# A change to a kernel

A Trainium2 kernel in raw Bass. Each change is traced through the code before it is run; then its result is given, and at the end why.

## The inputs

From the reference program:

~~~python
kernel_name = 'mk_prb_d1_jaxref_r4_b4ee80'
~~~

The reference program's inputs, by name, type and shape:

~~~text
L0_attn_x: float32 [2, 2048, 256]
L0_attn_Wq: float32 [256, 256]
L0_attn_Wk: float32 [256, 256]
L0_attn_Wv: float32 [256, 256]
L0_attn_Wo: float32 [256, 256]
L0_attn_bo: float32 [256]
L0_ffn_router_w: float32 [8, 256]
L0_ffn_expert_w1: float32 [8, 1024, 256]
L0_ffn_expert_w2: float32 [8, 256, 1024]
~~~

## The kernel

This version passes the check below. Parts that the changes do not touch are left out, as marked.

~~~python
from contextlib import ExitStack
import concourse.bass as bass
from concourse import mybir
ALU = mybir.AluOpType
ACT = mybir.ActivationFunctionType
F32 = mybir.dt.float32
F16 = mybir.dt.float16
I32 = mybir.dt.int32
AX = mybir.AxisListType.X
P = 128
B, SEQ, D = 2, 2048, 256
TOK = B * SEQ
NT = TOK // P
NW = SEQ // P
HEADS, LH, DH = 16, 4, 16
GD = (HEADS - LH) * DH
LD = LH * DH
KC = D // P
E, F, TOPK = 8, 1024, 2
FC = F // P
G = 2 * P
NG = (TOK * TOPK + E * (G - 1)) // G
NB = G // P * NG
PAD = P
BIG = 3.0e38
XS, WS, HS, AS = 256.0, 64.0, 16.0, 64.0
QS = 16.0
UN_XW, UN_AW, UN_HW = 1 / (XS * WS), 1 / (AS * WS), 1 / (HS * WS)
CQ, CK, CR, CV = 0, GD, 2 * GD, 2 * GD + E
NTOKC = CV + D
GA, GB = 128, 64
CTX = GA + 1 + GB + 1
VC = LD + CTX
DS = bass.ds
def block_kernel(nc, x, wq, wk, wv, wo, bo, rwt, w1c, w2c, out):
    with ExitStack() as ctx:
        def sb(name, shape, dt=F32):
            return ctx.enter_context(nc.sbuf_tensor(name, shape, dt))
        def sem(name):
            return ctx.enter_context(nc.semaphore(name))
        def pair(name, shape, dt=F32):
            return [sb(f"{name}{b}", shape, dt) for b in range(2)]
        xn_rows = nc.dram_tensor("xn_rows", (TOK + PAD, D), F32).ap()
        w1h, w1l = sb("w1h", [P, E * KC * F], F16), sb("w1l", [P, E * KC * F], F16)
        w2h, w2l = sb("w2h", [P, E * FC * D], F16), sb("w2l", [P, E * FC * D], F16)
        stage = pair("stage", [P, F])
        wtok = [sb(f"wtok{n}", [P, KC, NTOKC], F16) for n in "hl"]
        wqk = [sb(f"wqk{n}", [P, KC, 2, LH, 2, DH], F16) for n in "hl"]
        wout = [sb(f"wout{n}", [P, KC, D], F16) for n in "hl"]
        ident = sb("ident", [P, P])
# ... lines 51 to 55 left out
        xin, xn, xb = pair("xin", [P, D]), pair("xn", [P, D]), pair("xb", [P, D])
# ... lines 57 to 64 left out
        ss, pt = sb("ss", [P, LH, 2 * P]), sb("pt", [P, LH, 2, P])
        spare = pair("spare", [P, LH, 2 * P])
# ... lines 67 to 71 left out
        attn, res = pair("attn", [P, D]), pair("res", [P, D])
        rows_from, rows_to = pair("rows_from", [P, 2], I32), pair("rows_to", [P, 2], I32)
        ath, atl = pair("ath", [P, D], F16), pair("atl", [P, D], F16)
        bank = [ctx.enter_context(nc.psum_tensor(f"bank{n}", [P, 512], F32)) for n in range(8)]
        def view(t, off, *shape, dt=F32):
            n = 1
            for m in shape:
                n *= m
            flat = t[:].rearrange("p a b -> p (a b)") if len(t.shape) == 3 else (
                t[:].rearrange("p a b c -> p (a b c)") if len(t.shape) == 4 else t[:])
            if dt is F16:
                ap = flat[:, off:off + n // 2].bitcast(F16)
            else:
                ap = flat[:, off:off + n]
                if dt is not F32:
                    ap = ap.bitcast(dt)
            names = "abcd"[:len(shape)]
            if len(shape) == 1:
                return ap
            return ap.rearrange(f"p ({' '.join(names)}) -> p {' '.join(names)}",
                                **{c: m for c, m in zip(names[:-1], shape[:-1])})
        small = spare[1]
        c0 = 0
# ... lines 95 to 133 left out
        with nc.Block() as block:
            @block.sync
            def _(sp):
                for b in range(2):
                    sp.dma_start(xin[b][:], x[b * SEQ:b * SEQ + P, :]).then_inc(x_loaded[b], 16)
                for name, w in (("q", wq), ("k", wk), ("v", wv), ("o", wo)):
                    sp.dma_start(wsrc[name], w.rearrange("(k p) n -> p k n", p=P)).then_inc(got_w, 16)
                sp.dma_start(rsrc, rwt.rearrange("(k p) n -> p k n", p=P)).then_inc(got_w, 16)
                sp.dma_start(bias[:], bo.partition_broadcast(P)).then_inc(got_c, 16)
                for m, w in enumerate((w1c, w2c)):
                    sp.dma_start(stage[m][:], w[0:P, :]).then_inc(w_loaded[m], 16)
                sp.wait_ge(zeroed, 1)
                sp.dma_start(xn_rows[TOK:TOK + PAD, :], zero_rows).then_inc(padded, 16)
                sp.dma_start(out[TOK:TOK + PAD, :], zero_rows).then_inc(padded, 16)
                sp.wait_ge(got_c, 16)
                sp.wait_ge(padded, 32)
            @block.gpsimd
            def _(pool):
                pool.memset(ident[:], 0.0).then_inc(pool_const, 1)
                pool.memset(causal[:, 0:2 * P], 0.0).then_inc(pool_const, 1)
                pool.memset(causal[:, 2 * P:3 * P], BIG).then_inc(pool_const, 1)
                pool.memset(ctx_mask[:], 1.0).then_inc(pool_const, 1)
                pool.memset(minus_half[:], -0.5).then_inc(pool_const, 1)
                pool.memset(low_row[:], -QS * UN_XW).then_inc(pool_const, 1)
                pool.wait_ge(pool_const, 6)
                pool.affine_select(out=ident[:], in_=ident[:], compare_op=ALU.not_equal, fill=1.0, base=0,
                                   pattern=[[-1, P]], channel_multiplier=1).then_inc(pool_const, 1)
                pool.affine_select(out=causal[:, P:2 * P], in_=causal[:, P:2 * P], compare_op=ALU.is_ge,
                                   fill=BIG, base=0, pattern=[[-1, P]], channel_multiplier=1).then_inc(pool_const, 1)
                step = 8
                for c0, width in ((0, GA), (GA + 1, GB)):
                    v = ctx_mask[:, c0:c0 + width].rearrange("p (h e) -> p h e", e=DH)
                    for base, mult, sign in ((0, 1, -DH), (DH - 1, -1, DH)):
                        pool.wait_ge(pool_const, step)
                        pool.affine_select(out=v, in_=v, compare_op=ALU.is_ge, fill=0.0, base=base,
                                           pattern=[[sign, width // DH], [0, DH]],
                                           channel_multiplier=mult).then_inc(pool_const, 1)
                        step += 1
                for base, mult, sign in ((-DH, 1, -32), (31, -1, 32)):
                    pool.wait_ge(pool_const, step)
                    pool.affine_select(out=low_row[:, 0:LH], in_=low_row[:, 0:LH], compare_op=ALU.is_ge, fill=0.0,
                                       base=base, pattern=[[sign, LH]], channel_multiplier=mult).then_inc(pool_const, 1)
                    step += 1
                pool.memset(sm["one"], 1.0)
                for name, pattern, base, mult in (("order", [-1, E], E, 0), ("jiota", [1, NG], 0, 0),
                                                  ("pcol", [0, 1], 0, 1), ("tok", [P, NT], -TOK, 1)):
                    ins = pool.iota(sm[name], pattern=[pattern], base=base, channel_multiplier=mult,
                                    allow_small_or_imprecise_dtypes=True)
                ins.then_inc(pool_const, 1)
                pool.wait_ge(s["veps_in"], 1)
                pool.tensor_tensor(rstd[0][:], veps[0][:], minus_half[:], ALU.pow).then_inc(s["rstd_in"], 1)
            @block.scalar
            def _(act):
                act.wait_ge(got_w, 80)
                for dst, src in jobs:
                    act.activation(dst(0), src, ACT.Copy, scale=WS).then_inc(w_hi, 1)
            @block.vector
            def _(dve):
                for b in range(2):
                    dve.memset(kt[b][:], 0.0).then_inc(zeroed, 1)
                    dve.memset(val[b][1][:, 0:LD], 0.0)
                    dve.memset(cum[b][:], 0.0)
                    dve.memset(ke[b][:, GD:D], 0.0)
                    for odd in range(2):
                        dve.memset(val[b][odd][:, LD + GA:LD + GA + 1], 1.0)
                        dve.memset(val[b][odd][:, VC - 1:VC], 1.0)
                dve.wait_ge(x_loaded[0], 16)
                dve.bn_stats(stats[0][:], xin[0][:]).then_inc(s["stats_in"], 1)
                dve.wait_ge(s["stats_in"], 1)
                dve.bn_aggr(mv[0][:], stats[0][:]).then_inc(s["aggregated"], 1)
                dve.wait_ge(s["aggregated"], 1)
                dve.tensor_scalar(veps[0][:], mv[0][:, 1:2], 1e-5, None, ALU.add).then_inc(s["veps_in"], 1)
                dve.wait_ge(s["rstd_in"], 1)
                dve.tensor_scalar(xn[0][:], xin[0][:], mv[0][:, 0:1], rstd[0][:], ALU.subtract,
                                  ALU.mult).then_inc(s["xn_in"], 1)
                for c, (dst, src) in enumerate(jobs):
                    dve.wait_ge(w_hi, c + 1)
                    dve.scalar_tensor_tensor(out=dst(1), in0=src, scalar=WS, in1=dst(0),
                                             op0=ALU.mult, op1=ALU.subtract).then_inc(w_lo, 1)
                dve.wait_ge(pool_const, 14)
                dve.tensor_reduce(low_row[:, LH:LH + 1], low_row[:, 0:LH], AX, ALU.add)
                dve.wait_ge(w_lo, len(jobs))
                for b in range(2):
                    dve.memset(qs[b][:, GD:D], 0.0)
        def stepper(eng, name, first):
            value = eng.alloc_register(name)
            eng.reg_mov(value, first)
            def wait(semaphore, written_out=None):
                if written_out is not None:
                    eng.wait_ge(semaphore, written_out)
                else:
                    eng.wait_ge(semaphore, value)
                    eng.reg_add(value, value, 1)
            return wait
        class Step:
            def __init__(self, eng, i, b, u=None):
                self.eng, self.i, self.b, self.u = eng, i, b, i % 2 if u is None else u
            def has(self, off):
                return not isinstance(self.i, int) or 0 <= 2 * self.i + self.b + off < NT
            def last(self, n):
                return isinstance(self.i, int) and 2 * self.i + self.b == NT + n
            def row(self, off):
                return (self.b + off) % 2
# ... lines 237 to 244 left out
            def wait(self, semaphore, off):
                c = self.b + off + 1
                if isinstance(self.i, int):
                    if 2 * self.i + c > 0:
                        self.eng.wait_ge(semaphore, 2 * self.i + c)
                else:
                    self.eng.wait_ge(semaphore, 2 * self.i + c)
            def wait_dma(self, semaphores, off):
                k = self.window(off) + 1
                if not isinstance(k, int) or k > 0:
                    self.eng.wait_ge(semaphores[self.row(off)], 16 * k)
        HEAD = 4
        def tile_stepper(eng, name, off):
            wait = stepper(eng, name, HEAD + off + 1)
            return lambda semaphore, t: wait(semaphore, 2 * t.i + t.b + off + 1 if isinstance(t.i, int) else None)
        def steps(eng, emit):
            for t in range(HEAD):
                emit(Step(eng, t // 2, t % 2))
            with eng.Fori(HEAD // 4, (NT - 4) // 4) as n:
                for t in range(4):
                    emit(Step(eng, 2 * n + t // 2, t % 2, t // 2))
            for t in range(NT - 4, NT + 3):
                emit(Step(eng, t // 2, t % 2))
        def three(pe, dst, lhs, rhs, chunks):
            terms = [(k, a, c) for k in chunks for a, c in ((0, 0), (0, 1), (1, 0))]
            for n, (k, a, c) in enumerate(terms):
                ins = pe.matmul(dst, lhs(a, k), rhs(c, k), start=(n == 0), stop=(n == len(terms) - 1))
            return ins
        b_xnt, b_tok0, b_tok1, b_s, b_ctx, b_att, b_out = bank[0], bank[1], bank[2], bank[3:5], bank[5], bank[6], bank[7]
        TE = NT * E
# ... lines 275 to 277 left out
        both = view(spare[0], TE, NT, E, dt=F16)
# ... lines 279 to 281 left out
        nbk, nbi, incb, offb = view(xb[0], 0, E), view(xb[0], E, E, dt=I32), view(xb[0], 2 * E, E), view(xb[0], 3 * E, E)
        cmp = view(ss, 0, NG, E)
        CH, MB = 2, 4
# ... lines 285 to 287 left out
        slot_row = view(xn[0], 0, NB, dt=I32)
        slot_gate = view(xn[0], NB, NB)
        expert_of = view(xn[1], 0, NG, dt=I32)
# ... lines 291 to 309 left out
        def route_values(pool):
            val = sm["val"].rearrange("p t c v -> p (t c) v")
            pool.wait_ge(val_in, 1)
            with pool.Fori(0, NT * TOPK // CH // MB) as i:
                for m in range(MB):
# ... lines 315 to 317 left out
                    pool.tensor_tensor(blk_vals[m][:, 0, :, :], onehot_blk[m][:, 0:1, :].to_broadcast([P, 2, NB]),
                                       val[:, col, :].rearrange("p c v -> p (c v)").unsqueeze(2)
                                       .to_broadcast([P, 2, NB]), ALU.mult).then_inc(vals_in, 1)
        def route_act(act):
            act.wait_ge(gate_exp, 1)
# ... lines 323 to 334 left out
        def route_counts(pe):
# ... lines 336 to 339 left out
            pe.matmul(bank[0][:, 0:TE], tri, flat, start=True, stop=True)
            pe.matmul(bank[1][:, 0:TE], ones16, flat, start=True, stop=True).then_inc(counted, 1)
        def route_tables(pe):
            pe.wait_ge(zeros_in, 1)
# ... lines 344 to 355 left out
        done = [0]
        def then(dve, ins):
            done[0] += 1
            ins.then_inc(routed, 1)
            dve.wait_ge(routed, done[0])
        def per_token(ap):
            return ap.unsqueeze(2).to_broadcast([P, NT, E])
        def per_expert(ap):
            return ap.unsqueeze(1).to_broadcast([P, NT, E])
        def route_top2(dve):
# ... lines 366 to 375 left out
            pick(rest, sm["m2"], oh2)
            dve.tensor_tensor(both, oh1, oh2, ALU.add).then_inc(both_in, 1)
            dve.tensor_tensor(sm["dn"], sm["m2"], sm["m1"], ALU.subtract).then_inc(gate_exp, 1)
        def route_slots(dve):
# ... lines 380 to 393 left out
            then(dve, dve.tensor_tensor(rank, bank[0][:, 0:TE].rearrange("p (t e) -> p t e", e=E),
                                   excl.rearrange("p e t -> p t e"), ALU.add))
            then(dve, dve.tensor_scalar(nbi, incl[:, :, NT - 1], float(G - 1), None, ALU.add))
            then(dve, dve.tensor_scalar(nbi, nbi, 8, None, ALU.arith_shift_right))
            then(dve, dve.tensor_copy(nbk, nbi))
            then(dve, dve.tensor_tensor_scan(incb, sm["one"][:, 0:E], nbk, 0.0, ALU.mult, ALU.add))
            then(dve, dve.tensor_tensor(offb, incb, nbk, ALU.subtract))
# ... lines 401 to 434 left out
        with nc.Block() as block:
            @block.sync
            def _(sp):
                def load_x(t, off):
                    sp.dma_start(xin[t.row(off)][:], x[DS(t.first_row(off), P), :]).then_inc(x_loaded[t.row(off)], 16)
                def load_weights(t, off):
                    m, w = t.row(off), (w1c, w2c)[t.row(off)]
                    sp.dma_start(stage[m][:], w[DS(t.window(off) * P, P), :]).then_inc(w_loaded[m], 16)
                def store_xn(t, off):
                    b = t.row(off)
                    t.wait(s["xn_in"], off)
                    sp.dma_start(xn_rows[DS(t.first_row(off), P), :], xn[b][:]).then_inc(xn_stored[b], 16)
                def step(t):
                    if t.has(-3):
                        b = t.row(-3)
                        t.wait(s["res_in"], -3)
                        sp.dma_start(out[DS(t.first_row(-3), P), :], res[b][:]).then_inc(res_stored[b], 16)
                    if t.has(-2):
                        b = t.row(-2)
                        t.wait(s["res_in"], -4)
                        sp.dma_start(xb[b][:], x[DS(t.first_row(-2), P), :]).then_inc(xb_loaded[b], 16)
                    if t.has(1):
                        store_xn(t, 1)
                    if t.has(3):
                        load_x(t, 3)
                    if t.has(2):
                        t.wait(s["stage_lo"], 0)
                        load_weights(t, 2)
                first = Step(sp, 0, 0)
                store_xn(first, 0)
                load_x(first, 2)
                steps(sp, step)
                for b in range(2):
                    sp.wait_ge(xn_stored[b], 16 * NW)
                    sp.wait_ge(res_stored[b], 16 * NW)
            @block.gpsimd
            def _(pool):
                wait_hi = tile_stepper(pool, "hi_value", 0)
                def step(t):
                    if t.has(-1):
                        b = t.row(-1)
                        t.wait(s["kexp_in"], -1)
                        pool.tensor_tensor(ke[b][:, 0:GD], ke[b][:, 0:GD], krelu[b][:], ALU.add).then_inc(s["ke_in"], 1)
                    if t.has(1):
                        rstd_of(t, 1)
                    if t.has(-2):
                        b = t.row(-2)
                        t.wait(s["new_in"], -2)
                        t.wait(s["att_ps"], -2)
                        pool.tensor_tensor(cum[b][:], cum0[b][:], new1[b][:], ALU.add).then_inc(s["cum_in"], 1)
                        if t.last(1):
                            route_constants(pool)
                        t.wait_dma(xb_loaded, -2)
                        pool.tensor_tensor(xb[b][:], xb[b][:], bias[:], ALU.add).then_inc(s["xb_in"], 1)
                    if t.has(0):
                        m = t.row(0)
                        hi, lo = ((w1h, w1l), (w2h, w2l))[m]
                        wait_hi(s["stage_hi"], t)
                        pool.tensor_scalar(stage[m][:], stage[m][:], WS, 1.0, ALU.mult, ALU.mult).then_inc(s["stage_up"], 1)
                        t.wait(s["stage_up"], 0)
                        pool.tensor_tensor(lo[:, DS(t.window(0) * F, F)], stage[m][:], hi[:, DS(t.window(0) * F, F)],
                                           ALU.subtract).then_inc(s["stage_lo"], 1)
                def rstd_of(t, off):
                    b = t.row(off)
                    t.wait(s["veps_in"], off)
                    pool.tensor_tensor(rstd[b][:], veps[b][:], minus_half[:], ALU.pow).then_inc(s["rstd_in"], 1)
                steps(pool, step)
                route_values(pool)
# ... lines 503 to 669 left out
            def _(dve):
# ... lines 671 to 702 left out
                def step(t):
                    if t.has(-3):
# ... lines 705 to 708 left out
                        dve.scalar_tensor_tensor(out=res[b][:], in0=b_out[:, D:2 * D], scalar=UN_AW, in1=xb[b][:],
                                                 op0=ALU.mult, op1=ALU.add).then_inc(s["res_in"], 1)
                    if t.has(0):
                        b = t.row(0)
# ... lines 713 to 732 left out
                    if t.has(-1):
# ... lines 734 to 740 left out
                        t.wait(s["new0_in"], -1)
                        dve.tensor_tensor(cum0[b][:], cum[b][:], new0[b][:], ALU.add).then_inc(s["cum0_in"], 1)
                    if t.has(-2):
                        b = t.row(-2)
# ... lines 745 to 747 left out
                    if t.has(-1):
                        b = t.row(-1)
                        t.wait(s["cum0_in"], -1)
                        dve.tensor_scalar(den[b][:, :, 1], cum0[b][:, GA:CTX:GB + 1], 1e-6, None,
                                          ALU.add).then_inc(s["den_in"], 1)
                    if t.has(1):
                        normed(t, 1)
# ... lines 755 to 792 left out
                    if t.has(0):
                        b = t.row(0)
                        t.wait(s["qexp_in"], 0)
                        dve.tensor_reduce(qsum[b][:], heads(qs[b][:, 0:GD]), AX, ALU.add).then_inc(s["qsum_in"], 1)
                        t.wait(s["qsum_in"], 0)
                        dve.reciprocal(qrec[b][:], qsum[b][:]).then_inc(s["qrec_in"], 1)
# ... lines 799 to 806 left out
                        route_slots(dve)
                steps(dve, step_or_route)
                route_onehots(dve)
        H = G // P
        FQ = FC // 4
        bX, bH, bY = bank[0], bank[1:5], bank[5:7]
        xg = [[xin[0], xin[1]], [xb[0], xb[1]]]
        yg = [[res[0], res[1]], [attn[0], attn[1]]]
        xh = [view(stage[0], m * D, KC, G, dt=F16) for m in range(2)]
        xl = [view(stage[0], (2 + m) * D, KC, G, dt=F16) for m in range(2)]
        hid = [view(buf, q * FQ * G, FQ * G) for buf in (ss, small) for q in range(2)]
        hh, hl = view(pt, 0, FC, G, dt=F16), view(spare[0], 0, FC, G, dt=F16)
        names = ("xgt xgh_in xgl_in h0 h1 h2 h3 hid0 hid1 hid2 hid3 hh0 hh1 hh2 hh3 hl0 hl1 hl2 hl3 "
                 "y_ps0 y_ps1 y_in0 y_in1 from_in to_in").split()
        e = {n: sem("e_" + n) for n in names}
        gathered = [sem(f"gathered{m}") for m in range(2)]
        scattered = [sem(f"scattered{m}") for m in range(2)]
        def groups(run, emit, first=0):
            for j in range(first):
                emit(j // 2, j % 2)
            with run.Fori(first // 2, (NG - 3) // 2) as i:
                for m in range(2):
                    emit(i, m)
            for j in range(NG - 3, NG):
                emit(j // 2, j % 2)
        def upto(i, m, ahead=0):
            return 2 * i + (m + ahead + 3)
        def slot(i, m, ahead):
            return (m + ahead) % 2, i + (m + ahead) // 2
        def beyond(i, m, ahead):
            return isinstance(i, int) and 2 * i + m + ahead >= NG
        def quarter(ap, q):
            return ap[:, q * FQ:(q + 1) * FQ, :].rearrange("p f n -> p (f n)")
        with nc.Block() as block:
            @block.gpsimd
            def _(pool):
                wait_rows = stepper(pool, "rows_value", 1)
                wait_y = [stepper(pool, f"y{h}_value", 3) for h in range(H)]
                def gather(i, m, ahead):
                    if beyond(i, m, ahead):
                        return
                    n, _k = slot(i, m, ahead)
                    pool.wait_ge(e["from_in"], upto(i, m, ahead))
                    wait_rows(e["xgt"])
                    for h in range(H):
                        pool.indirect_dma_start(out=xg[n][h][:], out_offset=None, in_=xn_rows,
                                                in_offset=bass.IndirectOffsetOnAxis(ap=rows_from[n][:, h:h + 1], axis=0))\
                            .then_inc(gathered[n], 16)
                def step(i, m):
                    gather(i, m, 3)
                    n, k = slot(i, m, -1)
                    pool.wait_ge(e["to_in"], upto(i, m))
                    for h in range(H):
                        if h:
                            pool.wait_ge(scattered[m], 16 * (H * i + h))
                        elif not (isinstance(k, int) and k < 0):
                            pool.wait_ge(scattered[n], 16 * (H * k + H))
                        wait_y[h](e[f"y_in{h}"])
                        pool.indirect_dma_start(out=out, in_=yg[m][h][:], in_offset=None, compute_op=ALU.add,
                                                out_offset=bass.IndirectOffsetOnAxis(ap=rows_to[m][:, h:h + 1], axis=0))\
                            .then_inc(scattered[m], 16)
                for n in range(3):
                    gather(0, n, 0)
                groups(pool, step, first=2)
                for m in range(2):
                    pool.wait_ge(scattered[m], 16 * H * ((NG + 1 - m) // 2))
            @block.tensor
            def _(pe):
                for n in ("xgt", "h0", "h1", "h2", "h3", "y_ps0", "y_ps1"):
                    pe.sem_inc(e[n], 2)
                def turn_rows(i, m, ahead):
                    if beyond(i, m, ahead):
                        return
                    n, k = slot(i, m, ahead)
                    pe.wait_ge(gathered[n], 16 * (H * k + H))
                    pe.wait_ge(e["xgl_in"], upto(i, m, ahead - 1))
                    for h in range(H):
                        for c in range(KC):
                            c0 = c * G + h * P
                            ins = pe.transpose(bX[:, c0:c0 + P], xg[n][h][:, c * P:(c + 1) * P], ident[:])
                    ins.then_inc(e["xgt"], 1)
                def first(i, m, ahead, between=lambda: None):
                    if beyond(i, m, ahead):
                        return
                    n, k = slot(i, m, ahead)
                    which = pe.value_load(expert_of[0:1, DS(2 * i + m + ahead, 1)], min_val=0, max_val=E - 1)
                    pe.wait_ge(e["xgl_in"], upto(i, m, ahead))
                    xt = (xh[n], xl[n])
                    for f in range(FC):
                        if f == FC // 2:
                            between()
                        if f % FQ == 0:
                            pe.wait_ge(e[f"hid{f // FQ}"], upto(i, m, ahead - 1))
                        ins = three(pe, bH[f // FQ][:, f % FQ * G:(f % FQ + 1) * G],
                                    lambda a, c: (w1h, w1l)[a][:, DS(which * (KC * F) + (c * F + f * P), P)],
                                    lambda a, c: xt[a][:, c, :], range(KC))
                        if f % FQ == FQ - 1:
                            ins.then_inc(e[f"h{f // FQ}"], 1)
                def step(i, m):
                    first(i, m, 1)
                    turn_rows(i, m, 2)
                    which = pe.value_load(expert_of[0:1, DS(2 * i + m, 1)], min_val=0, max_val=E - 1)
                    for h in range(H):
                        pe.wait_ge(e[f"y_in{h}"], upto(i, m, -1))
                        for f in range(FC):
                            if h == 0 and f % FQ == 0:
                                pe.wait_ge(e[f"hl{f // FQ}"], upto(i, m))
                            for a, c in ((0, 0), (0, 1), (1, 0)):
                                ins = pe.matmul(bY[h][:, 0:D], (hh, hl)[a][:, f, h * P:(h + 1) * P],
                                                (w2h, w2l)[c][:, DS(which * (FC * D) + f * D, D)],
                                                start=(f == a == c == 0), stop=(f == FC - 1 and a == 1))
                        ins.then_inc(e[f"y_ps{h}"], 1)
                turn_rows(0, 0, 0)
                first(0, 0, 0, between=lambda: turn_rows(0, 1, 0))
                groups(pe, step)
            @block.scalar
            def _(act):
                for n in ("xgh_in", "hid0", "hid1", "hid2", "hid3", "hh0", "hh1", "hh2", "hh3"):
                    act.sem_inc(e[n], 2)
                def rows_hi(i, m, ahead):
                    if beyond(i, m, ahead):
                        return
                    n, _k = slot(i, m, ahead)
                    act.wait_ge(e["xgt"], upto(i, m, ahead))
                    act.wait_ge(e["h3"], upto(i, m, ahead - 2))
                    act.activation(xh[n].rearrange("p k n -> p (k n)"), bX[:], ACT.Copy,
                                   scale=XS).then_inc(e["xgh_in"], 1)
                def gelu(i, m, ahead, between=lambda: None):
                    if beyond(i, m, ahead):
                        return
                    for q in range(4):
                        if q == 2:
                            between()
                        act.wait_ge(e[f"h{q}"], upto(i, m, ahead))
                        act.wait_ge(e[f"hl{q}"], upto(i, m, ahead - 1))
                        act.activation(hid[q], bH[q][:], ACT.Gelu, scale=UN_XW).then_inc(e[f"hid{q}"], 1)
                def step(i, m):
                    act.wait_ge(e["y_ps1"], upto(i, m, -1))
                    for q in range(4):
                        act.wait_ge(e[f"hid{q}"], upto(i, m))
                        act.activation(quarter(hh, q), hid[q], ACT.Copy, scale=HS).then_inc(e[f"hh{q}"], 1)
                    gelu(i, m, 1)
                    rows_hi(i, m, 2)
                rows_hi(0, 0, 0)
                gelu(0, 0, 0, between=lambda: rows_hi(0, 1, 0))
                groups(act, step)
            @block.vector
            def _(dve):
                for n in ("xgl_in", "hl0", "hl1", "hl2", "hl3", "y_in0", "y_in1", "from_in", "to_in"):
                    dve.sem_inc(e[n], 2)
                def rows_of(i, m, ahead):
                    if beyond(i, m, ahead):
                        return
                    n, k = slot(i, m, ahead)
                    if not (isinstance(k, int) and k == 0):
                        dve.wait_ge(gathered[n], 16 * H * k)
                    dve.tensor_copy(rows_from[n][:], slot_row[:, DS(4 * i + H * (m + ahead), H)]).then_inc(e["from_in"], 1)
                def rows_lo(i, m, ahead):
                    if beyond(i, m, ahead):
                        return
                    n, _k = slot(i, m, ahead)
                    dve.wait_ge(e["xgh_in"], upto(i, m, ahead))
                    dve.scalar_tensor_tensor(out=xl[n].rearrange("p k n -> p (k n)"), in0=bX[:], scalar=XS,
                                             in1=xh[n].rearrange("p k n -> p (k n)"),
                                             op0=ALU.mult, op1=ALU.subtract).then_inc(e["xgl_in"], 1)
                def step(i, m):
                    for q in range(4):
                        dve.wait_ge(e[f"hh{q}"], upto(i, m))
                        dve.scalar_tensor_tensor(out=quarter(hl, q), in0=hid[q], scalar=HS, in1=quarter(hh, q),
                                                 op0=ALU.mult, op1=ALU.subtract).then_inc(e[f"hl{q}"], 1)
                    rows_of(i, m, 3)
                    if not (isinstance(i, int) and i == 0):
                        dve.wait_ge(scattered[m], 16 * H * i)
                    dve.tensor_copy(rows_to[m][:], slot_row[:, DS(4 * i + H * m, H)]).then_inc(e["to_in"], 1)
                    rows_lo(i, m, 2)
                    for h in range(H):
                        dve.wait_ge(e[f"y_ps{h}"], upto(i, m))
                        dve.tensor_scalar(yg[m][h][:], bY[h][:, 0:D], slot_gate[:, DS(4 * i + (H * m + h), 1)], UN_HW,
                                          ALU.mult, ALU.mult).then_inc(e[f"y_in{h}"], 1)
                for n in range(3):
                    rows_of(0, n, 0)
                rows_lo(0, 0, 0)
                rows_lo(0, 1, 0)
                groups(dve, step, first=2)
def kernel(**inputs):
    import numpy as _np
    import concourse.bacc as _bacc
    from concourse import mybir as _mybir
    from concourse.bass_utils import run_bass_kernel_spmd as _run
    a = {n: _np.asarray(v) for n, v in inputs.items()}
    w1 = a["L0_ffn_expert_w1"].transpose(0, 2, 1)
    w2 = a["L0_ffn_expert_w2"].transpose(0, 2, 1)
    w2 = w2.reshape(E, 2, FC // 2, P, D).transpose(0, 1, 3, 2, 4)
    arrays = {
        "x": a["L0_attn_x"].reshape(TOK, D),
        "wq": a["L0_attn_Wq"], "wk": a["L0_attn_Wk"], "wv": a["L0_attn_Wv"], "wo": a["L0_attn_Wo"],
        "bo": a["L0_attn_bo"],
        "rwt": a["L0_ffn_router_w"].T,
        "w1c": w1.reshape(E * KC * P, F),
        "w2c": w2.reshape(E * 2 * P, FC // 2 * D),
    }
    arrays = {n: _np.ascontiguousarray(v) for n, v in arrays.items()}
    nc = _bacc.Bacc("TRN2", target_bir_lowering=False, num_devices=1)
    args = [nc.dram_tensor(n, v.shape, _mybir.dt.from_np(v.dtype), kind="ExternalInput").ap()
            for n, v in arrays.items()]
    out = nc.dram_tensor("out", (TOK + PAD, D), F32, kind="ExternalOutput").ap()
    block_kernel(nc, *args, out)
    got = _run(nc, [arrays], core_ids=[0]).results[0]["out"]
    return got[:TOK].reshape(B, SEQ, D)
~~~

## The check

Each version is built for the chip and then run in the instruction-level simulator with its race detector on. The run must end, and the outputs must be finite and agree with the reference within bounds. A version can fail by a data race, a semaphore race, a deadlock, NaN or inf, wrong values, a read of memory that it has not written, or a refusal by the build. The simulator fills memory that was never written with NaN and refuses most reads of bytes that still belong to an earlier tile. The race detector takes semaphore waits and drains, with what follows from them, as order. Queue order serves between TensorE's matmuls and transposes, except in the row-tile case below; on another engine it does not order a compute instruction's write after an earlier compute instruction's read, whatever the distance. It also counts as data races, when nothing orders them, two engines on one PSUM bank and 32-partition quadrant, reads included; two matmuls from different row tiles of one tiling mode into one bank and quadrant; and two Pool instructions in which different Q7 cores both read or both write the same 16 partitions, the cores being counted from each operand's start partition. A wait on an engine's compute instruction covers its earlier compute instructions. Most reads of SBUF or PSUM bytes last written under another tensor's name are refused, padding included.

## Change 1, to the kernel above

~~~diff
--- before.py
+++ after.py
@@ -18,9 +18,9 @@
 KC = D // P
 E, F, TOPK = 8, 1024, 2
 FC = F // P
-G = 2 * P
+G = P
 NG = (TOK * TOPK + E * (G - 1)) // G
-NB = G // P * NG
+NB = NG
 PAD = P
 BIG = 3.0e38
 XS, WS, HS, AS = 256.0, 64.0, 16.0, 64.0
@@ -215,7 +215,7 @@
                 dve.wait_ge(w_lo, len(jobs))
                 for b in range(2):
                     dve.memset(qs[b][:, GD:D], 0.0)
-        def stepper(eng, name, first):
+        def stepper(eng, name, first, by=1):
             value = eng.alloc_register(name)
             eng.reg_mov(value, first)
             def wait(semaphore, written_out=None):
@@ -223,7 +223,7 @@
                     eng.wait_ge(semaphore, written_out)
                 else:
                     eng.wait_ge(semaphore, value)
-                    eng.reg_add(value, value, 1)
+                    eng.reg_add(value, value, by)
             return wait
         class Step:
             def __init__(self, eng, i, b, u=None):
@@ -394,7 +394,7 @@
             then(dve, dve.tensor_tensor(rank, bank[0][:, 0:TE].rearrange("p (t e) -> p t e", e=E),
                                    excl.rearrange("p e t -> p t e"), ALU.add))
             then(dve, dve.tensor_scalar(nbi, incl[:, :, NT - 1], float(G - 1), None, ALU.add))
-            then(dve, dve.tensor_scalar(nbi, nbi, 8, None, ALU.arith_shift_right))
+            then(dve, dve.tensor_scalar(nbi, nbi, 7, None, ALU.arith_shift_right))
             then(dve, dve.tensor_copy(nbk, nbi))
             then(dve, dve.tensor_tensor_scan(incb, sm["one"][:, 0:E], nbk, 0.0, ALU.mult, ALU.add))
             then(dve, dve.tensor_tensor(offb, incb, nbk, ALU.subtract))
@@ -807,187 +807,195 @@
                         route_slots(dve)
                 steps(dve, step_or_route)
                 route_onehots(dve)
-        H = G // P
-        FQ = FC // 4
-        bX, bH, bY = bank[0], bank[1:5], bank[5:7]
-        xg = [[xin[0], xin[1]], [xb[0], xb[1]]]
-        yg = [[res[0], res[1]], [attn[0], attn[1]]]
-        xh = [view(stage[0], m * D, KC, G, dt=F16) for m in range(2)]
-        xl = [view(stage[0], (2 + m) * D, KC, G, dt=F16) for m in range(2)]
-        hid = [view(buf, q * FQ * G, FQ * G) for buf in (ss, small) for q in range(2)]
-        hh, hl = view(pt, 0, FC, G, dt=F16), view(spare[0], 0, FC, G, dt=F16)
-        names = ("xgt xgh_in xgl_in h0 h1 h2 h3 hid0 hid1 hid2 hid3 hh0 hh1 hh2 hh3 hl0 hl1 hl2 hl3 "
-                 "y_ps0 y_ps1 y_in0 y_in1 from_in to_in").split()
+        FH = FC // 2
+        bX, bH, bY = bank[0], (bank[1:3], bank[3:5]), bank[5:7]
+        xg, yg = [xin[0], xin[1], xb[0], xb[1]], [res[0], res[1], attn[0], attn[1]]
+        row_from = [rows_from[n // 2][:, n % 2:n % 2 + 1] for n in range(4)]
+        row_to = [rows_to[n // 2][:, n % 2:n % 2 + 1] for n in range(4)]
+        xh = [view(stage[0], m * P, KC, G, dt=F16) for m in range(2)]
+        xl = [view(stage[0], (2 + m) * P, KC, G, dt=F16) for m in range(2)]
+        hid = [[view(buf, q * FH * G, FH * G) for q in range(2)] for buf in (ss, small)]
+        hh = [view(pt, m * (FC * G // 2), FC, G, dt=F16) for m in range(2)]
+        hl = [view(spare[0], m * (FC * G // 2), FC, G, dt=F16) for m in range(2)]
+        names = "xgt xgh_in xgl_in h0 h1 hid0 hid1 hh0 hh1 hl0 hl1 y_ps y_in from_in to_in".split()
         e = {n: sem("e_" + n) for n in names}
-        gathered = [sem(f"gathered{m}") for m in range(2)]
-        scattered = [sem(f"scattered{m}") for m in range(2)]
-        def groups(run, emit, first=0):
-            for j in range(first):
-                emit(j // 2, j % 2)
-            with run.Fori(first // 2, (NG - 3) // 2) as i:
-                for m in range(2):
-                    emit(i, m)
-            for j in range(NG - 3, NG):
-                emit(j // 2, j % 2)
-        def upto(i, m, ahead=0):
-            return 2 * i + (m + ahead + 3)
-        def slot(i, m, ahead):
-            return (m + ahead) % 2, i + (m + ahead) // 2
-        def beyond(i, m, ahead):
-            return isinstance(i, int) and 2 * i + m + ahead >= NG
-        def quarter(ap, q):
-            return ap[:, q * FQ:(q + 1) * FQ, :].rearrange("p f n -> p (f n)")
+        gathered = [sem(f"gathered{n}") for n in range(4)]
+        scattered = [sem(f"scattered{n}") for n in range(2)]
+        LEAD = 4
+        class Block:
+            def __init__(self, i, m):
+                self.i, self.m = i, m
+            def at(self, off):
+                return 4 * self.i + (self.m + off)
+            def has(self, off):
+                return not isinstance(self.i, int) or 0 <= self.at(off) < NG
+            def two(self, off):
+                return (self.m + off) % 2
+            def four(self, off):
+                return (self.m + off) % 4
+            def done(self, off):
+                return self.at(off) + (LEAD + 1)
+            def dma_done(self, off):
+                return 16 * (self.i + (self.m + off) // 4 + 1)
+            def dma_done_of_two(self, off):
+                return 16 * (2 * self.i + (self.m + off) // 2 + 1)
+        def blocks(run, emit):
+            for j in range(4):
+                emit(Block(0, j))
+            with run.Fori(1, (NG - 3) // 4) as i:
+                for m in range(4):
+                    emit(Block(i, m))
+            for j in range((NG - 3) // 4 * 4, NG):
+                emit(Block(j // 4, j % 4))
+        def half(ap, q):
+            return ap[:, q * FH:(q + 1) * FH, :].rearrange("p f n -> p (f n)")
         with nc.Block() as block:
             @block.gpsimd
             def _(pool):
-                wait_rows = stepper(pool, "rows_value", 1)
-                wait_y = [stepper(pool, f"y{h}_value", 3) for h in range(H)]
-                def gather(i, m, ahead):
-                    if beyond(i, m, ahead):
+                wait_rows, wait_y = stepper(pool, "rows_value", 1), stepper(pool, "y_value", LEAD + 1)
+                def gather(k, off):
+                    if not k.has(off):
                         return
-                    n, _k = slot(i, m, ahead)
-                    pool.wait_ge(e["from_in"], upto(i, m, ahead))
+                    n = k.four(off)
+                    pool.wait_ge(e["from_in"], k.done(off))
                     wait_rows(e["xgt"])
-                    for h in range(H):
-                        pool.indirect_dma_start(out=xg[n][h][:], out_offset=None, in_=xn_rows,
-                                                in_offset=bass.IndirectOffsetOnAxis(ap=rows_from[n][:, h:h + 1], axis=0))\
-                            .then_inc(gathered[n], 16)
-                def step(i, m):
-                    gather(i, m, 3)
-                    n, k = slot(i, m, -1)
-                    pool.wait_ge(e["to_in"], upto(i, m))
-                    for h in range(H):
-                        if h:
-                            pool.wait_ge(scattered[m], 16 * (H * i + h))
-                        elif not (isinstance(k, int) and k < 0):
-                            pool.wait_ge(scattered[n], 16 * (H * k + H))
-                        wait_y[h](e[f"y_in{h}"])
-                        pool.indirect_dma_start(out=out, in_=yg[m][h][:], in_offset=None, compute_op=ALU.add,
-                                                out_offset=bass.IndirectOffsetOnAxis(ap=rows_to[m][:, h:h + 1], axis=0))\
-                            .then_inc(scattered[m], 16)
+                    pool.indirect_dma_start(out=xg[n][:], out_offset=None, in_=xn_rows,
+                                            in_offset=bass.IndirectOffsetOnAxis(ap=row_from[n], axis=0))\
+                        .then_inc(gathered[n], 16)
+                def step(k):
+                    gather(k, 3)
+                    n = k.four(0)
+                    pool.wait_ge(e["to_in"], k.done(0))
+                    if k.has(-1):
+                        pool.wait_ge(scattered[k.two(-1)], k.dma_done_of_two(-1))
+                    wait_y(e["y_in"])
+                    pool.indirect_dma_start(out=out, in_=yg[n][:], in_offset=None, compute_op=ALU.add,
+                                            out_offset=bass.IndirectOffsetOnAxis(ap=row_to[n], axis=0))\
+                        .then_inc(scattered[k.two(0)], 16)
                 for n in range(3):
-                    gather(0, n, 0)
-                groups(pool, step, first=2)
-                for m in range(2):
-                    pool.wait_ge(scattered[m], 16 * H * ((NG + 1 - m) // 2))
+                    gather(Block(0, 0), n)
+                blocks(pool, step)
+                for n in range(2):
+                    pool.wait_ge(scattered[n], 16 * ((NG + 1 - n) // 2))
             @block.tensor
             def _(pe):
-                for n in ("xgt", "h0", "h1", "h2", "h3", "y_ps0", "y_ps1"):
-                    pe.sem_inc(e[n], 2)
-                def turn_rows(i, m, ahead):
-                    if beyond(i, m, ahead):
+                for n in ("xgt", "h0", "h1", "y_ps"):
+                    pe.sem_inc(e[n], LEAD)
+                def turn_rows(k, off):
+                    if not k.has(off):
                         return
-                    n, k = slot(i, m, ahead)
-                    pe.wait_ge(gathered[n], 16 * (H * k + H))
-                    pe.wait_ge(e["xgl_in"], upto(i, m, ahead - 1))
-                    for h in range(H):
-                        for c in range(KC):
-                            c0 = c * G + h * P
-                            ins = pe.transpose(bX[:, c0:c0 + P], xg[n][h][:, c * P:(c + 1) * P], ident[:])
+                    n, m = k.four(off), k.two(off)
+                    pe.wait_ge(gathered[n], k.dma_done(off))
+                    pe.wait_ge(e["xgl_in"], k.done(off - 2))
+                    for c in range(KC):
+                        c0 = m * D + c * P
+                        ins = pe.transpose(bX[:, c0:c0 + P], xg[n][:, c * P:(c + 1) * P], ident[:])
                     ins.then_inc(e["xgt"], 1)
-                def first(i, m, ahead, between=lambda: None):
-                    if beyond(i, m, ahead):
+                def first(k, off):
+                    if not k.has(off):
                         return
-                    n, k = slot(i, m, ahead)
-                    which = pe.value_load(expert_of[0:1, DS(2 * i + m + ahead, 1)], min_val=0, max_val=E - 1)
-                    pe.wait_ge(e["xgl_in"], upto(i, m, ahead))
-                    xt = (xh[n], xl[n])
+                    m = k.two(off)
+                    which = pe.value_load(expert_of[0:1, DS(k.at(off), 1)], min_val=0, max_val=E - 1)
+                    pe.wait_ge(e["xgl_in"], k.done(off))
+                    xt = (xh[m], xl[m])
                     for f in range(FC):
-                        if f == FC // 2:
-                            between()
-                        if f % FQ == 0:
-                            pe.wait_ge(e[f"hid{f // FQ}"], upto(i, m, ahead - 1))
-                        ins = three(pe, bH[f // FQ][:, f % FQ * G:(f % FQ + 1) * G],
+                        q = f // FH
+                        if f % FH == 0:
+                            pe.wait_ge(e[f"hid{q}"], k.done(off - 2))
+                        ins = three(pe, bH[m][q][:, f % FH * G:(f % FH + 1) * G],
                                     lambda a, c: (w1h, w1l)[a][:, DS(which * (KC * F) + (c * F + f * P), P)],
                                     lambda a, c: xt[a][:, c, :], range(KC))
-                        if f % FQ == FQ - 1:
-                            ins.then_inc(e[f"h{f // FQ}"], 1)
-                def step(i, m):
-                    first(i, m, 1)
-                    turn_rows(i, m, 2)
-                    which = pe.value_load(expert_of[0:1, DS(2 * i + m, 1)], min_val=0, max_val=E - 1)
-                    for h in range(H):
-                        pe.wait_ge(e[f"y_in{h}"], upto(i, m, -1))
-                        for f in range(FC):
-                            if h == 0 and f % FQ == 0:
-                                pe.wait_ge(e[f"hl{f // FQ}"], upto(i, m))
-                            for a, c in ((0, 0), (0, 1), (1, 0)):
-                                ins = pe.matmul(bY[h][:, 0:D], (hh, hl)[a][:, f, h * P:(h + 1) * P],
-                                                (w2h, w2l)[c][:, DS(which * (FC * D) + f * D, D)],
-                                                start=(f == a == c == 0), stop=(f == FC - 1 and a == 1))
-                        ins.then_inc(e[f"y_ps{h}"], 1)
-                turn_rows(0, 0, 0)
-                first(0, 0, 0, between=lambda: turn_rows(0, 1, 0))
-                groups(pe, step)
+                        if f % FH == FH - 1:
+                            ins.then_inc(e[f"h{q}"], 1)
+                def second(k):
+                    m = k.two(0)
+                    which = pe.value_load(expert_of[0:1, DS(k.at(0), 1)], min_val=0, max_val=E - 1)
+                    pe.wait_ge(e["y_in"], k.done(-2))
+                    for f in range(FC):
+                        if f % FH == 0:
+                            pe.wait_ge(e[f"hl{f // FH}"], k.done(0))
+                        for a, c in ((0, 0), (0, 1), (1, 0)):
+                            ins = pe.matmul(bY[m][:, 0:D], (hh, hl)[a][m][:, f, :],
+                                            (w2h, w2l)[c][:, DS(which * (FC * D) + f * D, D)],
+                                            start=(f == a == c == 0), stop=(f == FC - 1 and a == 1))
+                    ins.then_inc(e["y_ps"], 1)
+                def step(k):
+                    first(k, 1)
+                    turn_rows(k, 2)
+                    second(k)
+                turn_rows(Block(0, 0), 0)
+                turn_rows(Block(0, 0), 1)
+                first(Block(0, 0), 0)
+                blocks(pe, step)
             @block.scalar
             def _(act):
-                for n in ("xgh_in", "hid0", "hid1", "hid2", "hid3", "hh0", "hh1", "hh2", "hh3"):
-                    act.sem_inc(e[n], 2)
-                def rows_hi(i, m, ahead):
-                    if beyond(i, m, ahead):
+                for n in ("xgh_in", "hid0", "hid1", "hh0", "hh1"):
+                    act.sem_inc(e[n], LEAD)
+                def rows_hi(k, off):
+                    if not k.has(off):
                         return
-                    n, _k = slot(i, m, ahead)
-                    act.wait_ge(e["xgt"], upto(i, m, ahead))
-                    act.wait_ge(e["h3"], upto(i, m, ahead - 2))
-                    act.activation(xh[n].rearrange("p k n -> p (k n)"), bX[:], ACT.Copy,
+                    m = k.two(off)
+                    act.wait_ge(e["xgt"], k.done(off))
+                    act.wait_ge(e["h1"], k.done(off - 2))
+                    act.activation(xh[m].rearrange("p k n -> p (k n)"), bX[:, m * D:(m + 1) * D], ACT.Copy,
                                    scale=XS).then_inc(e["xgh_in"], 1)
-                def gelu(i, m, ahead, between=lambda: None):
-                    if beyond(i, m, ahead):
+                def gelu(k, off):
+                    if not k.has(off):
                         return
-                    for q in range(4):
-                        if q == 2:
-                            between()
-                        act.wait_ge(e[f"h{q}"], upto(i, m, ahead))
-                        act.wait_ge(e[f"hl{q}"], upto(i, m, ahead - 1))
-                        act.activation(hid[q], bH[q][:], ACT.Gelu, scale=UN_XW).then_inc(e[f"hid{q}"], 1)
-                def step(i, m):
-                    act.wait_ge(e["y_ps1"], upto(i, m, -1))
-                    for q in range(4):
-                        act.wait_ge(e[f"hid{q}"], upto(i, m))
-                        act.activation(quarter(hh, q), hid[q], ACT.Copy, scale=HS).then_inc(e[f"hh{q}"], 1)
-                    gelu(i, m, 1)
-                    rows_hi(i, m, 2)
-                rows_hi(0, 0, 0)
-                gelu(0, 0, 0, between=lambda: rows_hi(0, 1, 0))
-                groups(act, step)
+                    m = k.two(off)
+                    for q in range(2):
+                        act.wait_ge(e[f"h{q}"], k.done(off))
+                        act.wait_ge(e[f"hl{q}"], k.done(off - 2))
+                        act.activation(hid[m][q], bH[m][q][:], ACT.Gelu, scale=UN_XW).then_inc(e[f"hid{q}"], 1)
+                def step(k):
+                    m = k.two(0)
+                    act.wait_ge(e["y_ps"], k.done(-2))
+                    for q in range(2):
+                        act.wait_ge(e[f"hid{q}"], k.done(0))
+                        act.activation(half(hh[m], q), hid[m][q], ACT.Copy, scale=HS).then_inc(e[f"hh{q}"], 1)
+                    gelu(k, 1)
+                    rows_hi(k, 2)
+                rows_hi(Block(0, 0), 0)
+                rows_hi(Block(0, 0), 1)
+                gelu(Block(0, 0), 0)
+                blocks(act, step)
             @block.vector
             def _(dve):
-                for n in ("xgl_in", "hl0", "hl1", "hl2", "hl3", "y_in0", "y_in1", "from_in", "to_in"):
-                    dve.sem_inc(e[n], 2)
-                def rows_of(i, m, ahead):
-                    if beyond(i, m, ahead):
+                for n in ("xgl_in", "hl0", "hl1", "y_in", "from_in", "to_in"):
+                    dve.sem_inc(e[n], LEAD)
+                wait_scattered = [stepper(dve, f"scattered{n}_value", 16, 16) for n in range(2)]
+                def rows_of(k, off):
+                    if not k.has(off):
                         return
-                    n, k = slot(i, m, ahead)
-                    if not (isinstance(k, int) and k == 0):
-                        dve.wait_ge(gathered[n], 16 * H * k)
-                    dve.tensor_copy(rows_from[n][:], slot_row[:, DS(4 * i + H * (m + ahead), H)]).then_inc(e["from_in"], 1)
-                def rows_lo(i, m, ahead):
-                    if beyond(i, m, ahead):
+                    n = k.four(off)
+                    dve.tensor_copy(row_from[n], slot_row[:, DS(k.at(off), 1)]).then_inc(e["from_in"], 1)
+                def rows_lo(k, off):
+                    if not k.has(off):
                         return
-                    n, _k = slot(i, m, ahead)
-                    dve.wait_ge(e["xgh_in"], upto(i, m, ahead))
-                    dve.scalar_tensor_tensor(out=xl[n].rearrange("p k n -> p (k n)"), in0=bX[:], scalar=XS,
-                                             in1=xh[n].rearrange("p k n -> p (k n)"),
+                    m = k.two(off)
+                    dve.wait_ge(e["xgh_in"], k.done(off))
+                    dve.scalar_tensor_tensor(out=xl[m].rearrange("p k n -> p (k n)"), in0=bX[:, m * D:(m + 1) * D],
+                                             scalar=XS, in1=xh[m].rearrange("p k n -> p (k n)"),
                                              op0=ALU.mult, op1=ALU.subtract).then_inc(e["xgl_in"], 1)
-                def step(i, m):
-                    for q in range(4):
-                        dve.wait_ge(e[f"hh{q}"], upto(i, m))
-                        dve.scalar_tensor_tensor(out=quarter(hl, q), in0=hid[q], scalar=HS, in1=quarter(hh, q),
+                def step(k):
+                    m, n = k.two(0), k.four(0)
+                    for q in range(2):
+                        dve.wait_ge(e[f"hh{q}"], k.done(0))
+                        dve.scalar_tensor_tensor(out=half(hl[m], q), in0=hid[m][q], scalar=HS, in1=half(hh[m], q),
                                                  op0=ALU.mult, op1=ALU.subtract).then_inc(e[f"hl{q}"], 1)
-                    rows_of(i, m, 3)
-                    if not (isinstance(i, int) and i == 0):
-                        dve.wait_ge(scattered[m], 16 * H * i)
-                    dve.tensor_copy(rows_to[m][:], slot_row[:, DS(4 * i + H * m, H)]).then_inc(e["to_in"], 1)
-                    rows_lo(i, m, 2)
-                    for h in range(H):
-                        dve.wait_ge(e[f"y_ps{h}"], upto(i, m))
-                        dve.tensor_scalar(yg[m][h][:], bY[h][:, 0:D], slot_gate[:, DS(4 * i + (H * m + h), 1)], UN_HW,
-                                          ALU.mult, ALU.mult).then_inc(e[f"y_in{h}"], 1)
+                    rows_of(k, 3)
+                    rows_lo(k, 2)
+                    if k.has(-4):
+                        wait_scattered[k.two(-4)](scattered[k.two(-4)])
+                    dve.tensor_copy(row_to[n], slot_row[:, DS(k.at(0), 1)]).then_inc(e["to_in"], 1)
+                    dve.wait_ge(e["y_ps"], k.done(0))
+                    dve.tensor_scalar(yg[n][:], bY[m][:, 0:D], slot_gate[:, DS(k.at(0), 1)], UN_HW,
+                                      ALU.mult, ALU.mult).then_inc(e["y_in"], 1)
                 for n in range(3):
-                    rows_of(0, n, 0)
-                rows_lo(0, 0, 0)
-                rows_lo(0, 1, 0)
-                groups(dve, step, first=2)
+                    rows_of(Block(0, 0), n)
+                rows_lo(Block(0, 0), 0)
+                rows_lo(Block(0, 0), 1)
+                blocks(dve, step)
 def kernel(**inputs):
     import numpy as _np
     import concourse.bacc as _bacc
~~~

### Trace

1. Hunks in order.
- Constants: `G` goes from 256 to 128 and `NB` becomes `NG`.
- `stepper` gains `by=1`, used in its `reg_add`.
- `route_slots`: the shift goes from 8 to 7 on `nbi` (in `xb[0]`).
- Last phase, buffers: four `xg` and `yg` slots, `row_from`/`row_to` columns, two of each `xh`, `xl`, `hid`, `hh`, `hl`. Banks: `bX` = bank 0 in two halves, `bH` = banks 1-2 and 3-4, `bY` = banks 5-6.
- Last phase, semaphores: `e`, four `gathered`, two `scattered`, primed with `LEAD = 4`. `Block` and `blocks` replace `slot`, `upto` and `groups`.
- Each engine's body is rewritten. The preludes no longer use `between`.

2. Counts. `NG` = (8192 + 8·127)//128 = 9208//128 = 71, so `NB` = 71. `blocks` emits 0..3, then `Fori(1, 17)` gives 4..67, then 68..70: every block once. In the loop the largest look-ahead is 67 + 3 = 70, which exists. A shift by 7 after adding 127 is a ceiling division by 128, which agrees with `G`. Uses of `G` in the partly left-out `route_slots` are not visible.

3. Views. `xh` and `xl` take 128 fp32 columns each at 0, 128, 256, 384 of `stage[0]` (1024 columns). `hid` takes 512 at 0 and 512 in `ss` and in `small`, 1024 each. `hh` and `hl` take 512 columns per `m` in `pt` and `spare[0]`, 1024 each. `slot_row` and `slot_gate` end at column 142 of 256; `cmp` uses 568 of 1024. Everything fits, and the halves are disjoint.

4. Does the gather's slot reuse hold? Block j needs `from_in >= j + 5` (4 primed plus j + 1 copies) and `wait_rows(e["xgt"])`, which runs 1, 2, 3, ...: value j + 1, that is block j - 4 transposed. `turn_rows` waits for `gathered[n] >= 16(j//4 + 1)`. For j = 5 this is 32 on `gathered[1]`. One gather per semaphore is in flight, because the next needs `xgt` of the one before.

5. The old `dve.wait_ge(gathered[n], 16 * H * k)` before rewriting the indices is gone. At step j, `rows_of(k, 3)` rewrites the slot of block j - 1. Could that gather still be reading it? The same step has already waited for `hh0` and `hh1` of block j; these follow `hid`, `h`, and PE's `first` of block j, which comes after PE's wait on `gathered` for j - 1. That chain replaces the removed wait.

6. Scatters. Pool waits for block j - 1 on `scattered[k.two(-1)]`: for j = 4, 16·(2 + (-1) + 1) = 32 on `scattered[1]`, which is blocks 1 and 3. So scatters are serial, and no two share a semaphore in flight. DVE's `wait_scattered` starts at 16 and grows by 16: j = 4 waits 16 on `scattered[0]` (block 0), j = 6 waits 32 (block 2). `row_to[n]` and `yg[n]` are rewritten only after block j - 4's scatter. The final waits are 16·36 and 16·35, the totals of the even and odd blocks.

7. Double buffers. `first(j+1)` waits for `hid` of j - 1 before rewriting `bH[m]`; `gelu(j+1)` waits for `hl` of j - 1; `hh` of j waits for `y_ps` of j - 2, and `hl` of j follows `hh` of j. `second(j)` waits for `y_in` of j - 2. `rows_hi(j+2)` waits for `h1` of j. For j = 0 each such threshold is 3, below the primed 4. No cycle shows: in the prelude PE needs only the gathers and then `xgl_in >= 5`, which ACT and DVE produce from `xgt`.

8. Bank 0 is now shared by two blocks. `turn_rows(j)` waits `pe.wait_ge(e["xgl_in"], k.done(off - 2))`, the last use of the same half, not of the bank. Does anything keep PE out of the bank while ACT or DVE reads the other half? In the steady state `step` runs `first(k, 1)` first, with `pe.wait_ge(e["xgl_in"], k.done(off))`: block j + 1 has been read completely before `turn_rows(k, 2)`. At step 10 that is `xgl_in >= 16` before block 12 is transposed. `rows_hi(12)` then follows `xgt(12)`, hence `xgl_in(11)`. The loop is ordered.

9. The prelude has no such `first` between the two transposes:
`turn_rows(Block(0, 0), 0)`, `turn_rows(Block(0, 0), 1)`, `first(Block(0, 0), 0)`.
Block 0: `gathered[0] >= 16`, `xgl_in >= 3`; it writes bank 0, columns 0-255, and raises `xgt` to 5. Block 1: `gathered[1] >= 16`, and `xgl_in >= done(-1)` = 4, which DVE's `sem_inc` alone meets. It writes columns 256-511 of bank 0 on all 128 partitions.
ACT runs `rows_hi(Block(0, 0), 0)` after `xgt >= 5` and `h1 >= 3`, reading bank 0, columns 0-255. Neither waits for the other: PE's second transpose does not await `xgh_in` or `xgl_in` of block 0, and ACT's read does not await `xgt >= 6`.

10. Do disjoint columns excuse it? The Trainium skill's PSUM page says that engines touching one bank and 32-partition quadrant collide even at disjoint columns, with reads against reads included. The check counts the same pairs. The skill also notes that such readers mostly get wrong data on the chip.

11. The same prelude holds two more unordered pairs. DVE's `rows_lo(Block(0, 0), 0)` reads bank 0 after `xgh_in >= 5` while PE's block 1 transposes are free to run. ACT's `rows_hi(Block(0, 0), 1)` needs only `xgt >= 6` and `h1 >= 4`, so it can read bank 0 beside DVE's `rows_lo` of block 0. The former version placed `turn_rows(0, 1, 0)` in the middle of `first(0, 0, 0)`, after a wait on block 0's `xgl_in`. That order went with `between`.

12. Weighing. The first fault met is in the opening of the last phase: PE's transposes of block 1 against the reads of block 0, in one bank and every quadrant, with no wait chain between them. No earlier build fault, deadlock or value fault appears in the printed lines. The forecast is a data race reported as a PSUM bank conflict on bank 0.

Verdict before the run: it fails with a data race (chance of passing: 4 in 100).

### Result

The version failed with a data race.

~~~text
PsumBankConflict: PSUM bank conflict (core 0): PE WRITE(bank0) and the earlier Activation READ(bank0) both use PSUM bank 0, partitions 0-31, and nothing orders them: the earlier instruction is Activation instruction #655 and engine PE is only synchronized with Activation instructions through #654.
Prior Instruction I-6946 : ACT Activation wait:S[e_h1]>=3 out=[dt.float16@stage0_set:[[2048, 128], [1, 256]]] in=[dt.float32@bank0_set:[[512, 128], [1, 256]], 0, 256, 0] func=ActivationFunctionType.Copy  update:S[e_xgh_in]++1
Current Instruction I-3676 :  PE Matmult wait:S[e_xgl_in]>=4 out=[dt.float32@bank0_set+256:[[512, 128], [1, 128]]] in=[dt.float32@ident_set:[[128, 128], [1, 128]], dt.float32@xin1_set:[[256, 128], [1, 128]]] start_tensor_calc=True stop_tensor_calc=True is_transpose=True tile_size=(128, 128) tile_position=(0, 0) 
~~~

## Trying a fix

Step 9 found this fault: PE's wait `S[e_xgl_in]>=4` on the block 1 transpose is already met by priming, so its write to bank 0 is unordered against Activation instruction #655, the block 0 `rows_hi`. `turn_rows` must wait for the preceding block's `xgl_in`, which also orders step 11's pairs.

~~~diff
--- before.py
+++ after.py
@@ -887,5 +887,5 @@
                     n, m = k.four(off), k.two(off)
                     pe.wait_ge(gathered[n], k.dma_done(off))
-                    pe.wait_ge(e["xgl_in"], k.done(off - 2))
+                    pe.wait_ge(e["xgl_in"], k.done(off - 1))
                     for c in range(KC):
                         c0 = m * D + c * P
~~~

Block 1's transposes now need `xgl_in >= 5`, hence block 0's ACT and DVE reads; block 1's reads follow through `xgt >= 6`. Block 0 needs 4, which is primed, so no cycle appears. In every step `first(k, 1)` already waits for the same count. The remaining risk is a hidden fault later in the new pipeline or a wrong value from left-out routing code that depends on `G`. Chance of passing: 88 in 100.

The patched version passed the check.

The pass confirms that ordering PE's block 1 transposes after block 0's `xgl_in` cures the race, also for step 11's pairs by the code; the patched version was not run on a chip. Its cost is an overlap in the prelude, block 1's transposes beside block 0's reads, which one bank does not allow anyway. In `step` the count was already awaited. By the code, calling `first(Block(0, 0), 0)` before `turn_rows(Block(0, 0), 1)` would also do.

## Why change 1 failed

The deciding rule, in the check's text and the Trainium skill's PSUM page, counts bank and 32-partition quadrant, not columns.

In the kernel before the change, `pe.wait_ge(e["xgl_in"], upto(i, m, ahead - 1))` came to `>= 3` for block 1 over a priming of 2, so block 0 had been read.

On a chip. The same page measured TensorE writes against ScalarE reads colliding at disjoint columns, with an error and mostly wrong read data, when they overlap in time. This kernel on a chip: not run.

The trace in hindsight. Step 9 decided it, with step 10's rule.

Step 7 is false: "For j = 0 each such threshold is 3, below the primed 4". In its own indexing `first(j+1)` and `gelu(j+1)` wait for 4, `hh` and `second(j)` for 3, and `rows_hi(j+2)` for 5, which needs a real `h1` increment from block 0. No deadlock follows. Step 1's wording is loose: among the semaphores of the last phase, those in `e` are primed with `LEAD`; `gathered` and `scattered` are not.

Step 11's "That order went with `between`" is only part: the old `turn_rows` wait held it as well, and became `off - 2`. No run reported step 11's two further pairs, but the code leaves them unordered in the failing version.

Step 2 left `route_slots` uses of `G` open; the pass in the simulator settles them there.

To carry over. When a change splits one PSUM bank into two column buffers and relaxes the reuse wait to the same half, check the prelude too: on one bank and quadrant, every engine pair still needs order, whatever the columns.
